# First full version of the DLRM tower in raw Bass: embedding gather, two CIN layers folded into triple products, and a three-layer MLP

A Trainium2 kernel in raw Bass, reviewed for correctness before it was run.

## The reference

~~~python
import numpy as np
import jax
import jax.numpy as jnp
def _softmax(x, axis=-1):
    return jax.nn.softmax(x, axis=axis)
def _gelu(x):
    return jax.nn.gelu(x, approximate=True)
def _silu(x):
    return jax.nn.silu(x)
def _sigmoid(x):
    return jax.nn.sigmoid(x)
def _layernorm(x, axis=-1, eps=1e-05):
    m = jnp.mean(x, axis=axis, keepdims=True)
    v = jnp.var(x, axis=axis, keepdims=True)
    return (x - m) / jnp.sqrt(v + eps)
def _scatter_add(tgt, idx, src, axis=0):
    return tgt.at[idx].add(src)
def _segment_sum(src, seg, n):
    return jax.ops.segment_sum(src, seg, n)
kernel_name = 'mk_dlrm_tower_d1_rec_r8_32f0d0'
def setup_inputs(seed: int=0):
    np.random.seed(seed)
    _w = jnp.asarray
    def _rec_inputs():
        import jax
        import jax.numpy as jnp
        _tk = jax.random.key(seed)
        dense_ctx = jax.random.normal(jax.random.fold_in(_tk, 190), (512, 16), jnp.float32)
        ids = jnp.stack([jax.random.randint(jax.random.fold_in(_tk, 200 + f), (512,), 0, v, jnp.int32) for f, v in enumerate([1250, 1250, 1000, 1000, 1000, 12500, 12500, 1250, 12500, 1000, 1000, 125000, 125000, 1250, 12500, 12500, 12500, 1000, 125000, 125000, 125000, 12500, 12500, 1000, 125000, 12500])], axis=1)
        tbl_0 = 0.05 * jax.random.normal(jax.random.fold_in(_tk, 500 + 0), (1250, 32), jnp.float32)
        tbl_1 = 0.05 * jax.random.normal(jax.random.fold_in(_tk, 500 + 1), (1250, 32), jnp.float32)
        tbl_2 = 0.05 * jax.random.normal(jax.random.fold_in(_tk, 500 + 2), (1000, 32), jnp.float32)
        tbl_3 = 0.05 * jax.random.normal(jax.random.fold_in(_tk, 500 + 3), (1000, 32), jnp.float32)
        tbl_4 = 0.05 * jax.random.normal(jax.random.fold_in(_tk, 500 + 4), (1000, 32), jnp.float32)
        tbl_5 = 0.05 * jax.random.normal(jax.random.fold_in(_tk, 500 + 5), (12500, 32), jnp.float32)
        tbl_6 = 0.05 * jax.random.normal(jax.random.fold_in(_tk, 500 + 6), (12500, 32), jnp.float32)
        tbl_7 = 0.05 * jax.random.normal(jax.random.fold_in(_tk, 500 + 7), (1250, 32), jnp.float32)
        tbl_8 = 0.05 * jax.random.normal(jax.random.fold_in(_tk, 500 + 8), (12500, 32), jnp.float32)
        tbl_9 = 0.05 * jax.random.normal(jax.random.fold_in(_tk, 500 + 9), (1000, 32), jnp.float32)
        tbl_10 = 0.05 * jax.random.normal(jax.random.fold_in(_tk, 500 + 10), (1000, 32), jnp.float32)
        tbl_11 = 0.05 * jax.random.normal(jax.random.fold_in(_tk, 500 + 11), (125000, 32), jnp.float32)
        tbl_12 = 0.05 * jax.random.normal(jax.random.fold_in(_tk, 500 + 12), (125000, 32), jnp.float32)
        tbl_13 = 0.05 * jax.random.normal(jax.random.fold_in(_tk, 500 + 13), (1250, 32), jnp.float32)
        tbl_14 = 0.05 * jax.random.normal(jax.random.fold_in(_tk, 500 + 14), (12500, 32), jnp.float32)
        tbl_15 = 0.05 * jax.random.normal(jax.random.fold_in(_tk, 500 + 15), (12500, 32), jnp.float32)
        tbl_16 = 0.05 * jax.random.normal(jax.random.fold_in(_tk, 500 + 16), (12500, 32), jnp.float32)
        tbl_17 = 0.05 * jax.random.normal(jax.random.fold_in(_tk, 500 + 17), (1000, 32), jnp.float32)
        tbl_18 = 0.05 * jax.random.normal(jax.random.fold_in(_tk, 500 + 18), (125000, 32), jnp.float32)
        tbl_19 = 0.05 * jax.random.normal(jax.random.fold_in(_tk, 500 + 19), (125000, 32), jnp.float32)
        tbl_20 = 0.05 * jax.random.normal(jax.random.fold_in(_tk, 500 + 20), (125000, 32), jnp.float32)
        tbl_21 = 0.05 * jax.random.normal(jax.random.fold_in(_tk, 500 + 21), (12500, 32), jnp.float32)
        tbl_22 = 0.05 * jax.random.normal(jax.random.fold_in(_tk, 500 + 22), (12500, 32), jnp.float32)
        tbl_23 = 0.05 * jax.random.normal(jax.random.fold_in(_tk, 500 + 23), (1000, 32), jnp.float32)
        tbl_24 = 0.05 * jax.random.normal(jax.random.fold_in(_tk, 500 + 24), (125000, 32), jnp.float32)
        tbl_25 = 0.05 * jax.random.normal(jax.random.fold_in(_tk, 500 + 25), (12500, 32), jnp.float32)
        _rk = jax.random.fold_in(_tk, 7)
        W_top1 = 0.0606339 * jax.random.normal(jax.random.fold_in(_tk, 801), (272, 512), jnp.float32)
        W_top2 = 0.0441942 * jax.random.normal(jax.random.fold_in(_tk, 802), (512, 256), jnp.float32)
        W_top3 = 0.0625 * jax.random.normal(jax.random.fold_in(_tk, 803), (256, 1), jnp.float32)
        b_top1 = jnp.zeros((512,), jnp.float32)
        b_top2 = jnp.zeros((256,), jnp.float32)
        return (dense_ctx, ids, tbl_0, tbl_1, tbl_2, tbl_3, tbl_4, tbl_5, tbl_6, tbl_7, tbl_8, tbl_9, tbl_10, tbl_11, tbl_12, tbl_13, tbl_14, tbl_15, tbl_16, tbl_17, tbl_18, tbl_19, tbl_20, tbl_21, tbl_22, tbl_23, tbl_24, tbl_25, W_top1, b_top1, W_top2, b_top2, W_top3)
    dense_ctx, ids, tbl_0, tbl_1, tbl_2, tbl_3, tbl_4, tbl_5, tbl_6, tbl_7, tbl_8, tbl_9, tbl_10, tbl_11, tbl_12, tbl_13, tbl_14, tbl_15, tbl_16, tbl_17, tbl_18, tbl_19, tbl_20, tbl_21, tbl_22, tbl_23, tbl_24, tbl_25, W_top1, b_top1, W_top2, b_top2, W_top3 = _rec_inputs()
    def _L0_rec_setup():
        import jax, jax.numpy as jnp
        import numpy as np
        M_FIELDS = 26
        H1 = 128
        H2 = 128
        BATCH = 256
        EMB_K = 32
        def _cin_layer(x_prev, x0, W, b):
            return jnp.einsum('bik,bjk,hij->bhk', x_prev, x0, W) + b[None, :, None]
        key = jax.random.key(seed)
        k0, k1, k2, k3, k4 = jax.random.split(key, 5)
        inputs = jax.random.normal(k0, (BATCH, M_FIELDS, EMB_K), dtype=jnp.float32)
        W1 = jax.random.normal(k1, (H1, M_FIELDS, M_FIELDS), dtype=jnp.float32) * 0.05
        b1 = jax.random.normal(k2, (H1,), dtype=jnp.float32) * 0.05
        W2 = jax.random.normal(k3, (H2, H1, M_FIELDS), dtype=jnp.float32) * 0.05
        b2 = jax.random.normal(k4, (H2,), dtype=jnp.float32) * 0.05
        return {'inputs': inputs, 'W1': W1, 'b1': b1, 'W2': W2, 'b2': b2}
    _L0_rec_all = _L0_rec_setup()
    _L0_rec_in = {k: v for k, v in _L0_rec_all.items() if k in ('W1', 'b1', 'W2', 'b2')}
    del _L0_rec_all
    return {'dense_ctx': dense_ctx, 'ids': ids, 'tbl_0': tbl_0, 'tbl_1': tbl_1, 'tbl_2': tbl_2, 'tbl_3': tbl_3, 'tbl_4': tbl_4, 'tbl_5': tbl_5, 'tbl_6': tbl_6, 'tbl_7': tbl_7, 'tbl_8': tbl_8, 'tbl_9': tbl_9, 'tbl_10': tbl_10, 'tbl_11': tbl_11, 'tbl_12': tbl_12, 'tbl_13': tbl_13, 'tbl_14': tbl_14, 'tbl_15': tbl_15, 'tbl_16': tbl_16, 'tbl_17': tbl_17, 'tbl_18': tbl_18, 'tbl_19': tbl_19, 'tbl_20': tbl_20, 'tbl_21': tbl_21, 'tbl_22': tbl_22, 'tbl_23': tbl_23, 'tbl_24': tbl_24, 'tbl_25': tbl_25, 'W_top1': W_top1, 'b_top1': b_top1, 'W_top2': W_top2, 'b_top2': b_top2, 'W_top3': W_top3, 'L0_rec_W1': _L0_rec_in['W1'], 'L0_rec_b1': _L0_rec_in['b1'], 'L0_rec_W2': _L0_rec_in['W2'], 'L0_rec_b2': _L0_rec_in['b2']}
def reference(dense_ctx, ids, tbl_0, tbl_1, tbl_2, tbl_3, tbl_4, tbl_5, tbl_6, tbl_7, tbl_8, tbl_9, tbl_10, tbl_11, tbl_12, tbl_13, tbl_14, tbl_15, tbl_16, tbl_17, tbl_18, tbl_19, tbl_20, tbl_21, tbl_22, tbl_23, tbl_24, tbl_25, W_top1, b_top1, W_top2, b_top2, W_top3, L0_rec_W1, L0_rec_b1, L0_rec_W2, L0_rec_b2):
    import jax
    import jax.numpy as jnp
    def _L0_rec_ref(inputs, W1, b1, W2, b2):
        import jax, jax.numpy as jnp
        import numpy as np
        M_FIELDS = 26
        H1 = 128
        H2 = 128
        BATCH = 256
        EMB_K = 32
        def _cin_layer(x_prev, x0, W, b):
            return jnp.einsum('bik,bjk,hij->bhk', x_prev, x0, W) + b[None, :, None]
        x1 = _cin_layer(inputs, inputs, W1, b1)
        x2 = _cin_layer(x1, inputs, W2, b2)
        res = jnp.concatenate([x1, x2], axis=1)
        return jnp.sum(res, axis=-1)
    e = jnp.stack([tbl_0[ids[:, 0]], tbl_1[ids[:, 1]], tbl_2[ids[:, 2]], tbl_3[ids[:, 3]], tbl_4[ids[:, 4]], tbl_5[ids[:, 5]], tbl_6[ids[:, 6]], tbl_7[ids[:, 7]], tbl_8[ids[:, 8]], tbl_9[ids[:, 9]], tbl_10[ids[:, 10]], tbl_11[ids[:, 11]], tbl_12[ids[:, 12]], tbl_13[ids[:, 13]], tbl_14[ids[:, 14]], tbl_15[ids[:, 15]], tbl_16[ids[:, 16]], tbl_17[ids[:, 17]], tbl_18[ids[:, 18]], tbl_19[ids[:, 19]], tbl_20[ids[:, 20]], tbl_21[ids[:, 21]], tbl_22[ids[:, 22]], tbl_23[ids[:, 23]], tbl_24[ids[:, 24]], tbl_25[ids[:, 25]]], axis=1)
    z = _L0_rec_ref(e, L0_rec_W1, L0_rec_b1, L0_rec_W2, L0_rec_b2)
    z = z.reshape(z.shape[0], -1)
    h = jnp.concatenate([z, dense_ctx], axis=1)
    h = jnp.maximum(h @ W_top1 + b_top1, 0.0)
    h = jnp.maximum(h @ W_top2 + b_top2, 0.0)
    y = h @ W_top3
    return y
_drawn_inputs = setup_inputs
def setup_inputs(seed=0):
    import zlib
    import numpy as np
    out = dict(_drawn_inputs(seed))
    spreads = {'b_top1': (0.0, 0.8), 'b_top2': (0.0, 0.8)}
    factors = {'tbl_0': 8.0,
     'tbl_1': 8.0,
     'tbl_2': 8.0,
     'tbl_3': 8.0,
     'tbl_4': 8.0,
     'tbl_5': 8.0,
     'tbl_6': 8.0,
     'tbl_7': 8.0,
     'tbl_8': 8.0,
     'tbl_9': 8.0,
     'tbl_10': 8.0,
     'tbl_11': 8.0,
     'tbl_12': 8.0,
     'tbl_13': 8.0,
     'tbl_14': 8.0,
     'tbl_15': 8.0,
     'tbl_16': 8.0,
     'tbl_17': 8.0,
     'tbl_18': 8.0,
     'tbl_19': 8.0,
     'tbl_20': 8.0,
     'tbl_21': 7.526,
     'tbl_22': 8.0,
     'tbl_23': 8.0,
     'tbl_24': 8.0,
     'tbl_25': 8.0,
     'L0_rec_W1': 8.0,
     'L0_rec_W2': 3.983,
     'dense_ctx': 6.003}
    for name, (base, spread) in spreads.items():
        noise = np.random.default_rng([zlib.crc32(name.encode()), seed]).standard_normal(out[name].shape)
        drawn = base * np.exp(spread * noise) if base else spread * noise
        out[name] = jnp.asarray(drawn.astype(out[name].dtype))
    for name, factor in factors.items():
        out[name] = (out[name] * factor).astype(out[name].dtype)
    return out
~~~

## The kernel

A first version; none has passed the check yet.

The kernel computes both CIN layers from sums over the embedding dimension of products of three fields. It folds W1 and W2 once into coefficients for ordered triples (i ≤ j ≤ l), so each block of 128 samples needs only pair products, a block-diagonal matmul and a weighting matmul. DVE 32×32 transposes put (quarter, k) on the partitions, and three chunks of pairs fit the 128 output partitions. Pool gathers, DVE pair products, PE matmuls and ScalarE evacuations of neighbouring blocks overlap under hand-written semaphores, and two rooms of SBUF are reused: `room_b` within weight preparation, and `room_a` between weight preparation and the main loop.

~~~python
from contextlib import ExitStack
import concourse.bass as bass
from concourse import mybir
F32 = mybir.dt.float32
I32 = mybir.dt.int32
ALU = mybir.AluOpType
ACT = mybir.ActivationFunctionType
P = 128
QUARTERS = 4
ROWS = P // QUARTERS
def tri(j):
    return j * (j + 1) // 2
def chunks_of_pairs(fields):
    cuts, j0, room = [], 0, P - 1
    for j in range(fields + 1):
        if j == fields or tri(j + 1) - tri(j0) > room:
            cuts.append((j0, j))
            j0, room = j, P
    return cuts
def dlrm_tower(nc, dense, ids, tables, W_top1, b_top1, W_top2, b_top2, W_top3, W1, b1, W2, b2, out):
    BATCH, ND = dense.shape
    NF = ids.shape[1]
    K = tables[0].shape[1]
    H = W1.shape[0]
    H1, H2 = W_top2.shape
    BLOCKS = BATCH // P
    assert H == P and K == P // QUARTERS and BATCH % P == 0 and H1 % P == 0 and H2 % P == 0
    M1, M2 = H1 // P, H2 // P
    HALF = NF // 2
    CH = chunks_of_pairs(NF)
    assert len(CH) == 3
    NCH = len(CH)
    PAIRS = [tri(b) - tri(a) + (c == 0) for c, (a, b) in enumerate(CH)]
    CONST = PAIRS[0] - 1
    LS = [NF + 1 - a for a, _ in CH]
    LOFF = [sum(LS[:c]) for c in range(NCH)]
    WIDE = [n * QUARTERS for n in LS]
    PER = [4, 8, 8]
    assert all(n * w <= 512 for n, w in zip(PER, WIDE))
    GROUPS = [ROWS // n for n in PER]
    GOFF = [sum(GROUPS[:c]) for c in range(NCH)]
    NG = sum(GROUPS)
    RING = 4
    CUTS = [0, HALF, NF - 3, NF]
    LOW = HALF * HALF
    FW = LOW + (NF - HALF) * NF + 1
    def pos(a, b):
        return a * HALF + b if a < HALF else LOW + (a - HALF) * NF + b
    with ExitStack() as ctx:
        def sb(name, shape, dt=F32):
            return ctx.enter_context(nc.sbuf_tensor(name, shape, dt))
        def bank(name):
            return ctx.enter_context(nc.psum_tensor(name, [P, 512], F32))
        def sem(name):
            return ctx.enter_context(nc.semaphore(name))
        idx = sb("idx", [P, BLOCKS, NF], I32)
        idx_now = sb("idx_now", [P, NF], I32)
        emb = sb("emb", [P, NF, K])
        embT = sb("embT", [P, ROWS, NF])
        diag = sb("diag", [P, ROWS, NF + 1, QUARTERS])
        pairs = [sb(f"pairs{c}", [P, ROWS, PAIRS[c]]) for c in range(NCH)]
        T = sb("T", [P, sum(LS), P])
        w1_nat = sb("w1_nat", [P, NF, NF])
        w1f = sb("w1f", [P, FW])
        F = sb("F", [P, NF, FW])
        room_a = sb("room_a", [P, sum(LS) * P])
        w2_nat = room_a[:, 0:H * NF].rearrange("p (i l) -> p i l", l=NF)
        w12 = room_a[:, :].rearrange("p (l h) -> p l h", h=P)
        TRI = sum(PAIRS[c] * LS[c] for c in range(NCH))
        room_b = sb("room_b", [P, max(TRI, NF * H)])
        w2t = room_b[:, 0:NF * H].rearrange("p (l h) -> p l h", h=H)
        toff = [sum(PAIRS[d] * LS[d] for d in range(c)) for c in range(NCH)]
        w12t = [room_b[:, toff[c]:toff[c] + PAIRS[c] * LS[c]].rearrange("p (l n) -> p l n", n=PAIRS[c])
                for c in range(NCH)]
        top1 = sb("top1", [P, 2, H1])
        top1d = sb("top1d", [ND + 1, H1])
        top2 = sb("top2", [P, M1, H2])
        top3 = sb("top3", [P, M2])
        b2_sb = sb("b2_sb", [P, 1])
        kb2 = sb("kb2", [P, 1])
        bt2 = sb("bt2", [P, M2])
        dense_nat = sb("dense_nat", [P, BLOCKS, ND + 1])
        denseT = sb("denseT", [ND + 1, BLOCKS, P])
        ident = sb("ident", [P, P])
        z = sb("z", [P, 2, P])
        h1 = sb("h1", [P, M1, P])
        h2 = sb("h2", [P, M2, P])
        y = sb("y", [1, P])
        ring = [bank(f"ring{n}") for n in range(RING)]
        z_ps = bank("z_ps")
        h1_ps = bank("h1_ps")
        h2_ps = bank("h2_ps")
        turn_ps = bank("turn_ps")
        y_ps = h2_ps[0:1, M2 * P:(M2 + 1) * P]
        s_ids = sem("s_ids")
        s_w1 = sem("s_w1")
        s_w2 = sem("s_w2")
        s_dense = sem("s_dense")
        s_top = sem("s_top")
        s_ident0 = sem("s_ident0")
        s_ident = sem("s_ident")
        s_idx = sem("s_idx")
        s_emb = [sem(f"s_emb{f}") for f in range(NF)]
        s_gone = sem("s_gone")
        s_set = sem("s_set")
        s_w1f0 = sem("s_w1f0")
        s_w1f = sem("s_w1f")
        s_turned = sem("s_turned")
        s_pairs = sem("s_pairs")
        s_fold = sem("s_fold")
        s_w12t = sem("s_w12t")
        s_kb2 = sem("s_kb2")
        s_diag = sem("s_diag")
        s_dT_ps = sem("s_dT_ps")
        s_dT = sem("s_dT")
        s_w2t_ps = sem("s_w2t_ps")
        s_w2t = sem("s_w2t")
        s_F_ps = sem("s_F_ps")
        s_F = sem("s_F")
        s_w12_ps = sem("s_w12_ps")
        s_w12 = sem("s_w12")
        s_T_ps = sem("s_T_ps")
        s_T = sem("s_T")
        s_z_ps = sem("s_z_ps")
        s_z = sem("s_z")
        s_h1_ps = sem("s_h1_ps")
        s_h1 = sem("s_h1")
        s_h2_ps = sem("s_h2_ps")
        s_h2 = sem("s_h2")
        s_y_ps = sem("s_y_ps")
        s_y = sem("s_y")
        s_out = sem("s_out")
        SLICES = [(c, n) for c in range(NCH) for n in range(LS[c])]
        W12_BATCHES = [SLICES[n:n + 4] for n in range(0, len(SLICES), 4)]
        W2_BATCHES = [range(n, min(n + 4, NF)) for n in range(0, NF, 4)]
        NTOP = 7
        block = ctx.enter_context(nc.Block())
        @block.sync
        def _(sp):
            sp.dma_start(idx[:, :, :], ids.rearrange("(q p) f -> p q f", p=P)).then_inc(s_ids, 16)
            sp.dma_start(w1_nat[:, :, :], W1).then_inc(s_w1, 16)
            sp.dma_start(w1f[:, FW - 1:FW], b1.rearrange("(p o) -> p o", o=1)).then_inc(s_w1, 16)
            sp.dma_start(room_a[0:P // 2, 0:H * NF], W2.rearrange("h i l -> h (i l)")[0:P // 2, :]).then_inc(s_w2, 16)
            sp.dma_start(dense_nat[:, :, 0:ND], dense.rearrange("(q p) d -> p q d", p=P)).then_inc(s_dense, 16)
            sp.dma_start(top1[:, :, :], W_top1[0:2 * P, :].rearrange("(c p) n -> p c n", p=P)).then_inc(s_top, 16)
            sp.dma_start(top1d[0:ND, :], W_top1[2 * P:2 * P + ND, :]).then_inc(s_top, 16)
            sp.dma_start(top1d[ND:ND + 1, :], b_top1.rearrange("(o n) -> o n", o=1)).then_inc(s_top, 16)
            sp.dma_start(top2[:, :, :], W_top2.rearrange("(c p) n -> p c n", p=P)).then_inc(s_top, 16)
            sp.dma_start(b2_sb[:, :], b2.rearrange("(p o) -> p o", o=1)).then_inc(s_top, 16)
            with nc.allow_non_contiguous_dma(reason="a few hundred words"):
                sp.dma_start(bt2[:, :], b_top2.rearrange("(c p) -> p c", p=P)).then_inc(s_top, 16)
                sp.dma_start(top3[:, :], W_top3.rearrange("(c p) o -> p (c o)", p=P)).then_inc(s_top, 16)
            with nc.sync.Fori(0, BLOCKS) as b:
                sp.wait_ge(s_y, b + 1)
                sp.dma_start(out[bass.ds(b * P, P), :].rearrange("p o -> o p"), y[:, :]).then_inc(s_out, 16)
            sp.wait_ge(s_out, 16 * BLOCKS)
        @block.gpsimd
        def _(pool):
            nc.gpsimd.memset(ident[:, :], 0.0).then_inc(s_ident0, 1)
            pool.wait_ge(s_ident0, 1)
            nc.gpsimd.affine_select(out=ident[:, :], in_=ident[:, :], compare_op=ALU.not_equal, fill=1.0, base=0,
                                    pattern=[[-1, P]], channel_multiplier=1).then_inc(s_ident, 1)
            pool.wait_ge(s_ids, 16)
            def gathers(b, later):
                if later:
                    for f in range(NF):
                        pool.wait_ge(s_emb[f], b * 16)
                nc.gpsimd.tensor_copy(idx_now[:, :], idx[:, b, :] if not later else
                                      idx[:, bass.ds(b, 1), :].rearrange("p o f -> p (o f)")).then_inc(s_idx, 1)
                pool.wait_ge(s_idx, b + 1)
                for f in range(NF):
                    if later:
                        pool.wait_ge(s_turned, b * NF - NF + f + 1)
                    nc.gpsimd.indirect_dma_start(emb[:, f, :], None, tables[f],
                                                 bass.IndirectOffsetOnAxis(ap=idx_now[:, f:f + 1], axis=0)
                                                 ).then_inc(s_emb[f], 16)
            gathers(0, False)
            with nc.gpsimd.Fori(1, BLOCKS) as b:
                gathers(b, True)
        @block.scalar
        def _(act):
            act.dma_start(room_a[P // 2:P, 0:H * NF], W2.rearrange("h i l -> h (i l)")[P // 2:P, :]).then_inc(s_w2, 16)
            act.wait_ge(s_dT_ps, 1)
            nc.scalar.copy(denseT[:, :, :].rearrange("p b (r q) -> p b q r", q=QUARTERS),
                           h1_ps[0:ND + 1, :].rearrange("p (b q r) -> p b q r", b=BLOCKS, q=QUARTERS)).then_inc(s_dT, 1)
            for n, batch in enumerate(W2_BATCHES):
                act.wait_ge(s_w2t_ps, n + 1)
                nc.scalar.copy(w2t[:, batch[0]:batch[-1] + 1, :],
                               ring[n % 2][:, 0:len(batch) * P].rearrange("p (l h) -> p l h", h=P)).then_inc(s_w2t, 1)
            for c in range(NF):
                act.wait_ge(s_F_ps, c + 1)
                nc.scalar.copy(F[:, c, :], ring[2 + c % 2][:, 0:FW]).then_inc(s_F, 1)
            act.wait_ge(s_top, 16 * NTOP)
            nc.scalar.mul(kb2[:, :], b2_sb[:, :], float(K)).then_inc(s_kb2, 1)
            def spread(b):
                for part in range(len(CUTS) - 1):
                    f0, f1 = CUTS[part], CUTS[part + 1]
                    act.wait_ge(s_turned, NF * b + f1)
                    for q in range(QUARTERS):
                        quarter = slice(q * ROWS, (q + 1) * ROWS)
                        last = nc.scalar.copy(diag[quarter, :, f0:f1, q], embT[quarter, :, f0:f1])
                    last.then_inc(s_diag, 1)
            def keep_T(b, c):
                for g in range(GROUPS[c]):
                    n = GOFF[c] + g
                    act.wait_ge(s_T_ps, NG * b + n + 1)
                    src = ring[n % RING][0:PAIRS[c], 0:PER[c] * WIDE[c]].rearrange(
                        "p (r l q) -> p l r q", r=PER[c], q=QUARTERS)
                    dst = T[0:PAIRS[c], LOFF[c]:LOFF[c] + LS[c],
                            g * PER[c] * QUARTERS:(g + 1) * PER[c] * QUARTERS].rearrange(
                        "p l (r q) -> p l r q", q=QUARTERS)
                    nc.scalar.copy(dst, src).then_inc(s_T, 1)
            def keep_z(b):
                act.wait_ge(s_z_ps, b + 1)
                nc.scalar.copy(z[:, 0, :], z_ps[:, 0:P])
                nc.scalar.activation(z[:, 1, :], z_ps[:, P:2 * P], ACT.Identity, bias=kb2[:, 0:1]).then_inc(s_z, 1)
            def relu1(b):
                act.wait_ge(s_h1_ps, b + 1)
                nc.scalar.activation(h1[:, :, :], h1_ps[:, 0:M1 * P].rearrange("p (m n) -> p m n", n=P),
                                     ACT.Relu).then_inc(s_h1, 1)
            def relu2(b):
                act.wait_ge(s_h2_ps, b + 1)
                for m in range(M2):
                    last = nc.scalar.activation(h2[:, m, :], h2_ps[:, m * P:(m + 1) * P], ACT.Relu, bias=bt2[:, m:m + 1])
                last.then_inc(s_h2, 1)
            def keep_y(b, later=True):
                act.wait_ge(s_y_ps, b + 1)
                if later:
                    act.wait_ge(s_out, 16 * b)
                nc.scalar.copy(y[:, :].rearrange("p (q r) -> p r q", q=QUARTERS),
                               y_ps.rearrange("p (r q) -> p r q", q=QUARTERS)).then_inc(s_y, 1)
            act.wait_ge(s_set, 1)
            spread(0)
            for c in range(NCH):
                keep_T(0, c)
            for n, batch in enumerate(W12_BATCHES):
                act.wait_ge(s_w12_ps, n + 1)
                nc.scalar.copy(w12[:, 4 * n:4 * n + len(batch), :],
                               (turn_ps if n % 2 else h1_ps)[:, 0:len(batch) * P].rearrange(
                                   "p (l h) -> p l h", h=P)).then_inc(s_w12, 1)
            act.wait_ge(s_kb2, 1)
            keep_z(0)
            spread(1)
            keep_T(1, 0)
            relu1(0)
            keep_T(1, 1)
            relu2(0)
            keep_T(1, 2)
            keep_y(0, False)
            with nc.scalar.Fori(1, BLOCKS - 1) as b:
                keep_z(b)
                spread(b + 1)
                keep_T(b + 1, 0)
                relu1(b)
                keep_T(b + 1, 1)
                relu2(b)
                keep_T(b + 1, 2)
                keep_y(b)
            keep_z(BLOCKS - 1)
            relu1(BLOCKS - 1)
            relu2(BLOCKS - 1)
            keep_y(BLOCKS - 1)
        @block.vector
        def _(dve):
            nc.vector.memset(diag[:, :, :, :], 0.0)
            nc.vector.memset(dense_nat[:, :, ND:ND + 1], 1.0)
            nc.vector.memset(pairs[0][:, :, CONST:CONST + 1], 1.0).then_inc(s_set, 1)
            dve.wait_ge(s_set, 1)
            for q in range(QUARTERS):
                last = nc.vector.memset(diag[q * ROWS:(q + 1) * ROWS, :, NF, q], 1.0)
            last.then_inc(s_set, 1)
            dve.wait_ge(s_w1, 32)
            low = w1f[:, 0:LOW].rearrange("p (a b) -> p a b", b=HALF)
            high = w1f[:, LOW:FW - 1].rearrange("p (a b) -> p a b", b=NF)
            turned = w1_nat[:, :, :].rearrange("p a b -> p b a")
            nc.vector.tensor_tensor(low, w1_nat[:, 0:HALF, 0:HALF], turned[:, 0:HALF, 0:HALF], ALU.add)
            nc.vector.tensor_tensor(high, w1_nat[:, HALF:NF, :], turned[:, HALF:NF, :], ALU.add).then_inc(s_w1f0, 1)
            flat = w1_nat[:, :, :].rearrange("p a b -> p (a b)")
            dve.wait_ge(s_w1f0, 1)
            nc.vector.tensor_copy(w1f[:, 0:LOW:HALF + 1], flat[:, 0:HALF * (NF + 1) - NF:NF + 1])
            nc.vector.tensor_copy(w1f[:, LOW + HALF:FW - 1:NF + 1],
                                  flat[:, HALF * (NF + 1):NF * NF:NF + 1]).then_inc(s_w1f, 1)
            def turn(b, f):
                dve.wait_ge(s_emb[f], 16 * (b + 1))
                nc.vector.transpose(embT[:, :, f], emb[:, f, :]).then_inc(s_turned, 1)
            def multiply(b, j):
                c = [n for n in range(NCH) if CH[n][0] <= j < CH[n][1]][0]
                at = tri(j) - tri(CH[c][0])
                dve.wait_ge(s_turned, NF * b + j + 1)
                last = nc.vector.tensor_tensor(pairs[c][:, :, at:at + j + 1], embT[:, :, 0:j + 1],
                                               embT[:, :, j:j + 1].to_broadcast([P, ROWS, j + 1]), ALU.mult)
                if j == CH[c][1] - 1:
                    last.then_inc(s_pairs, 1)
            def products(b, later):
                for f in range(NF + 1):
                    if f < NF:
                        if later and f in CUTS:
                            dve.wait_ge(s_diag, 3 * b - 2 + CUTS.index(f))
                        turn(b, f)
                    if f > 0:
                        for c in range(NCH):
                            if later and f - 1 == CH[c][0]:
                                dve.wait_ge(s_T_ps, NG * b - NG + GOFF[c] + GROUPS[c])
                        multiply(b, f - 1)
            products(0, False)
            dve.wait_ge(s_F, NF)
            for c in range(NCH):
                for j in range(*CH[c]):
                    j0 = CH[c][0]
                    at = tri(j) - tri(j0)
                    w = w12t[c]
                    nc.vector.tensor_copy(w[:, j - j0:NF - j0, at + j:at + j + 1], F[:, j:NF, pos(j, j):pos(j, j) + 1])
                    nc.vector.tensor_copy(w[:, NF - j0, at:at + j + 1], w1f[:, pos(j, 0):pos(j, j) + 1])
                    for l0, l1 in ((j, HALF), (max(j, HALF), NF)):
                        if j > 0 and l0 < l1:
                            step = pos(l0 + 1, 0) - pos(l0, 0) if l1 - l0 > 1 else 1
                            nc.vector.tensor_tensor(
                                w[:, l0 - j0:l1 - j0, at:at + j], F[:, l0:l1, pos(j, 0):pos(j, j)],
                                F[:, 0:j, pos(l0, j):pos(l1 - 1, j) + 1:step].rearrange("p i l -> p l i"), ALU.add)
            nc.vector.tensor_copy(w12t[0][:, 0:NF, CONST:CONST + 1], F[:, :, FW - 1:FW])
            nc.vector.tensor_copy(w12t[0][:, NF, CONST:CONST + 1], w1f[:, FW - 1:FW]).then_inc(s_fold, 1)
            dve.wait_ge(s_fold, 1)
            for c in range(NCH):
                for j in range(*CH[c]):
                    j0 = CH[c][0]
                    at = tri(j) - tri(j0)
                    w = w12t[c]
                    for l0, l1 in ((j + 1, HALF), (max(j + 1, HALF), NF)):
                        if l0 < l1:
                            step = NF if l0 >= HALF else HALF
                            rows = F[:, j, pos(l0, 0):pos(l1 - 1, 0) + step].rearrange("p (l i) -> p l i", i=step)
                            part = w[:, l0 - j0:l1 - j0, at:at + j + 1]
                            last = nc.vector.tensor_tensor(part, part, rows[:, :, 0:j + 1], ALU.add)
            last.then_inc(s_w12t, 1)
            with nc.vector.Fori(1, BLOCKS) as b:
                products(b, True)
        @block.tensor
        def _(pe):
            pe.wait_ge(s_ident, 1)
            pe.wait_ge(s_dense, 16)
            pe.wait_ge(s_set, 1)
            for b in range(BLOCKS):
                last = nc.tensor.transpose(h1_ps[0:ND + 1, b * P:(b + 1) * P], dense_nat[:, b, :], ident[:, :])
            last.then_inc(s_dT_ps, 1)
            pe.wait_ge(s_w2, 32)
            for n, batch in enumerate(W2_BATCHES):
                if n >= 2:
                    pe.wait_ge(s_w2t, n - 1)
                for l in batch:
                    last = nc.tensor.transpose(ring[n % 2][:, (l - batch[0]) * P:(l - batch[0] + 1) * P],
                                               w2_nat[:, :, l], ident[:, :])
                last.then_inc(s_w2t_ps, 1)
            pe.wait_ge(s_w1f, 1)
            for c in range(NF):
                pe.wait_ge(s_w2t, c // 4 + 1)
                if c >= 2:
                    pe.wait_ge(s_F, c - 1)
                nc.tensor.matmul(ring[2 + c % 2][:, 0:FW], w2t[:, c, :], w1f[:, :],
                                 start=True, stop=True).then_inc(s_F_ps, 1)
            def sums(b, c, first=False):
                pe.wait_ge(s_pairs, NCH * b + c + 1)
                if c == 0:
                    pe.wait_ge(s_diag, (len(CUTS) - 1) * (b + 1))
                for g in range(GROUPS[c]):
                    n = GOFF[c] + g
                    if not first or n >= RING:
                        pe.wait_ge(s_T, NG * b + n - RING + 1)
                    for i in range(PER[c]):
                        r = g * PER[c] + i
                        last = nc.tensor.matmul(
                            ring[n % RING][0:PAIRS[c], i * WIDE[c]:(i + 1) * WIDE[c]], pairs[c][:, r, :],
                            diag[:, r, CH[c][0]:NF + 1, :], start=True, stop=True)
                    last.then_inc(s_T_ps, 1)
            def weigh(b):
                for c in range(NCH):
                    pe.wait_ge(s_T, NG * b + GOFF[c] + GROUPS[c])
                    n = PAIRS[c]
                    at = LOFF[c] + LS[c] - 1
                    nc.tensor.matmul(z_ps[:, 0:P], w12[0:n, at, :], T[0:n, at, :], start=(c == 0), stop=(c == NCH - 1))
                for c in range(NCH):
                    n = PAIRS[c]
                    for at in range(LOFF[c], LOFF[c] + LS[c] - 1):
                        last = nc.tensor.matmul(z_ps[:, P:2 * P], w12[0:n, at, :], T[0:n, at, :],
                                                start=(at == 0), stop=(at == sum(LS) - 2))
                last.then_inc(s_z_ps, 1)
            def layer1(b, dense_block):
                pe.wait_ge(s_z, b + 1)
                for m in range(M1):
                    o = h1_ps[:, m * P:(m + 1) * P]
                    cols = slice(m * P, (m + 1) * P)
                    nc.tensor.matmul(o, top1d[:, cols], dense_block, start=True, stop=False)
                    nc.tensor.matmul(o, top1[:, 0, cols], z[:, 0, :], start=False, stop=False)
                    last = nc.tensor.matmul(o, top1[:, 1, cols], z[:, 1, :], start=False, stop=True)
                last.then_inc(s_h1_ps, 1)
            def layer2(b):
                pe.wait_ge(s_h1, b + 1)
                for m in range(M2):
                    for c in range(M1):
                        last = nc.tensor.matmul(h2_ps[:, m * P:(m + 1) * P], top2[:, c, m * P:(m + 1) * P], h1[:, c, :],
                                                start=(c == 0), stop=(c == M1 - 1))
                last.then_inc(s_h2_ps, 1)
            def layer3(b):
                pe.wait_ge(s_h2, b + 1)
                for m in range(M2):
                    last = nc.tensor.matmul(y_ps, top3[:, m:m + 1], h2[:, m, :], start=(m == 0), stop=(m == M2 - 1))
                last.then_inc(s_y_ps, 1)
            pe.wait_ge(s_F, NF)
            pe.wait_ge(s_set, 2)
            for c in range(NCH):
                sums(0, c, True)
            pe.wait_ge(s_w12t, 1)
            pe.wait_ge(s_dT, 1)
            for n, batch in enumerate(W12_BATCHES):
                if n >= 2:
                    pe.wait_ge(s_w12, n - 1)
                for i, (c, l) in enumerate(batch):
                    last = nc.tensor.transpose((turn_ps if n % 2 else h1_ps)[0:PAIRS[c], i * P:(i + 1) * P],
                                               w12t[c][:, l, :], ident[:, :])
                last.then_inc(s_w12_ps, 1)
            pe.wait_ge(s_w12, len(W12_BATCHES))
            pe.wait_ge(s_top, 16 * NTOP)
            with nc.tensor.Fori(0, BLOCKS - 1) as b:
                weigh(b)
                sums(b + 1, 0)
                layer1(b, denseT[:, bass.ds(b, 1), :].rearrange("p o n -> p (o n)"))
                sums(b + 1, 1)
                layer2(b)
                sums(b + 1, 2)
                layer3(b)
            weigh(BLOCKS - 1)
            layer1(BLOCKS - 1, denseT[:, BLOCKS - 1, :])
            layer2(BLOCKS - 1)
            layer3(BLOCKS - 1)
def kernel(**inputs):
    import numpy as np
    import concourse.bacc as bacc
    from concourse.bass_utils import run_bass_kernel_spmd as run
    nc = bacc.Bacc("TRN2", target_bir_lowering=False, num_devices=1)
    arrays, aps = {}, {}
    for name, value in inputs.items():
        a = np.ascontiguousarray(value)
        arrays[f"in_{name}"] = a
        aps[name] = nc.dram_tensor(f"in_{name}", a.shape, mybir.dt.from_np(a.dtype), kind="ExternalInput").ap()
    batch, fields = aps["ids"].shape
    out = nc.dram_tensor("out_y", (batch, 1), F32, kind="ExternalOutput").ap()
    dlrm_tower(nc, aps["dense_ctx"], aps["ids"], [aps[f"tbl_{f}"] for f in range(fields)],
               aps["W_top1"], aps["b_top1"], aps["W_top2"], aps["b_top2"], aps["W_top3"],
               aps["L0_rec_W1"], aps["L0_rec_b1"], aps["L0_rec_W2"], aps["L0_rec_b2"], out)
    return run(nc, [arrays], core_ids=[0]).results[0]["out_y"]
~~~

## The check

The check is the build for the chip, then a run in the instruction-level simulator with its race detector on. The run must end, and the outputs must be finite and agree with the reference within bounds. The ways it can end:

A. it passes
B. a data race: two accesses to the same memory (SBUF, PSUM or DRAM) that nothing orders, a PSUM bank conflict among them
C. a semaphore race: a wait that different increments can meet, or an increment or clear that is not ordered with a wait and can change what the wait sees
D. deadlock or hang: instructions wait on each other for ever, whether the build finds the cycle, the simulator stops, or the run times out
E. NaN or inf turns up in an output or on the way
F. wrong values: finite, but they differ from the reference by more than the check allows
G. a read of memory that was never written or still holds another tile's data, or an access out of bounds
H. the build refuses the kernel: no space, an operand or instruction that the hardware rules do not allow, or a check of the builder such as low-precision accumulation
I. the chip stops the program with an error

## The review, before the run

Sizes. The chunks are (0,15), (15,21), (21,26), so PAIRS = [121,111,120], LS = [27,12,6], FW = 508 and NG = 16. SBUF comes to about 208,700 bytes per partition. The Trainium skill's SBUF page gives about 208 KiB usable (212,992 bytes), so it fits with little to spare. PSUM uses exactly 8 banks, and there are 63 semaphores.

**room_b, least trusted.** `w12t` is a set of views of `room_b`, whose words 0–3327 hold `w2t` first. The overwrite is ordered: DVE waits `s_F, NF`, which follows every F matmul. Coverage is the problem.
- The first fold pass writes `w[:, j - j0:NF - j0, ...]` and the ranges `(j, HALF), (max(j, HALF), NF)`, so only l ≥ j, plus the l = NF slot.
- The second pass adds only for l ≥ j+1. Slots with j0 ≤ l < j are never written, and no memset touches `room_b`.
- The PE transpose reads whole slices, `w12t[c][:, l, :]`. `weigh` multiplies all `w12[0:n, at, :]` by `T[0:n, at, :]`.
- T is not zero there, because `sums` takes `diag[:, r, CH[c][0]:NF + 1, :]` for every pair of the chunk. These coefficients have to be zero.

Chunk 0 lies at words 0–3266, so its gaps hold stale `w2t`: finite but wrong. Chunk 1 starts at 3267. Its slice l = 15 has only pairs 0–15 written, and from pair 61 on (word 3328) the gap was never written by anything. Chunk 2 starts at 4599, and its slice l = 21 is unwritten from pair 22 on. Never-written bytes are NaN in the simulator. They pass through the transpose into PSUM, on the way to `w12`, `z_ps[:, P:2 * P]`, z and the MLP.

**w12 evacuation.** The transposes write `[0:PAIRS[c], ...]`, at most 121 partitions. The ScalarE copy reads `(turn_ps if n % 2 else h1_ps)[:, 0:len(batch) * P]`, all 128. Partitions 121–127 of both banks were never written; the dense transposes used only 17 partitions of `h1_ps`. `weigh` never uses those rows, but the copy reads NaN already at batch 0.

**Checked and safe.**
- Ring: `s_T ≥ NG*b + n - 3` frees bank n%4. The W2 and F phases use separate bank pairs, and `s_w2t` reaches 7 and `s_F` 26 before `sums` begins.
- embT: turn(b,f) waits `s_diag` 3b-2, 3b-1 and 3b at f = 0, 13 and 23. multiply waits `s_turned`, which covers the same-engine read-after-write.
- pairs: rewritten only after `s_T_ps` covers the previous block's chunk. The constant column 120 stays untouched.
- diag and T: spread(b+1) and keep_T(b+1) follow keep_z(b), which waits for weigh(b).
- emb and idx_now: refilled only after `s_turned` and all of `s_emb`.
- h2_ps and y_ps share a bank. layer3 waits `s_h2`; layer2(b+1) waits for relu1(b+1), which follows keep_y(b).
- y: keep_y waits `s_out, 16 * b`. `s_top` gets 7×16 and `s_w2` 2×16.
- Deadlock: in each trip the PE order weigh, sums, layer1, sums, layer2, sums, layer3 meets the ScalarE order keep_z, spread, keep_T, relu1, keep_T, relu2, keep_T, keep_y without a cycle.
- Accumulation groups in each bank run one after another, so a later start cannot clear an open sum.
- Index maths: pos(13,13) = 182 and pos(25,25) = 506 match the diagonal slices. Column order r*4+q agrees in T, denseT and the final y copy. K·b1 comes from the constant pair and K·b2 from `kb2`.

**Remaining doubts.** The build could refuse `"(c p) o -> p (c o)"`, the 3-D moving operand against a 2-D output, or the tight SBUF. Same-engine write-after-read on embT rests on program order.

The never-written slots make a pass implausible. The symptom should be NaN, unless the tool names the unwritten read itself.

A 0.02, B 0.05, C 0.02, D 0.03, E 0.50, F 0.06, G 0.24, H 0.07, I 0.01
Forecast: E.

## The result

The version read memory that it had not written, or went out of bounds.

~~~text
RuntimeError: Attempt to read data for psum tensor h1_ps (id: 6) accessed memory that's partially uninitialized
~~~

## The repair

A later version passed the same check. Against the failing version:

~~~diff
--- before.py
+++ after.py
@@ -41,6 +41,7 @@
     GOFF = [sum(GROUPS[:c]) for c in range(NCH)]
     NG = sum(GROUPS)
     RING = 4
+    PARTS = [0, NF // 3, 2 * NF // 3, NF]
     CUTS = [0, HALF, NF - 3, NF]
     LOW = HALF * HALF
     FW = LOW + (NF - HALF) * NF + 1
@@ -101,7 +102,7 @@
         s_ident = sem("s_ident")
         s_idx = sem("s_idx")
         s_emb = [sem(f"s_emb{f}") for f in range(NF)]
-        s_gone = sem("s_gone")
+        s_room = sem("s_room")
         s_set = sem("s_set")
         s_w1f0 = sem("s_w1f0")
         s_w1f = sem("s_w1f")
@@ -130,8 +131,7 @@
         s_y_ps = sem("s_y_ps")
         s_y = sem("s_y")
         s_out = sem("s_out")
-        SLICES = [(c, n) for c in range(NCH) for n in range(LS[c])]
-        W12_BATCHES = [SLICES[n:n + 4] for n in range(0, len(SLICES), 4)]
+        W12_BATCHES = [(c, range(n, min(n + 4, LS[c]))) for c in range(NCH) for n in range(0, LS[c], 4)]
         W2_BATCHES = [range(n, min(n + 4, NF)) for n in range(0, NF, 4)]
         NTOP = 7
         block = ctx.enter_context(nc.Block())
@@ -162,18 +162,21 @@
                                     pattern=[[-1, P]], channel_multiplier=1).then_inc(s_ident, 1)
             pool.wait_ge(s_ids, 16)
             def gathers(b, later):
-                if later:
-                    for f in range(NF):
-                        pool.wait_ge(s_emb[f], b * 16)
-                nc.gpsimd.tensor_copy(idx_now[:, :], idx[:, b, :] if not later else
-                                      idx[:, bass.ds(b, 1), :].rearrange("p o f -> p (o f)")).then_inc(s_idx, 1)
-                pool.wait_ge(s_idx, b + 1)
-                for f in range(NF):
+                for part in range(len(PARTS) - 1):
+                    f0, f1 = PARTS[part], PARTS[part + 1]
                     if later:
-                        pool.wait_ge(s_turned, b * NF - NF + f + 1)
-                    nc.gpsimd.indirect_dma_start(emb[:, f, :], None, tables[f],
-                                                 bass.IndirectOffsetOnAxis(ap=idx_now[:, f:f + 1], axis=0)
-                                                 ).then_inc(s_emb[f], 16)
+                        pool.wait_ge(s_turned, b * NF - NF + f1)
+                        pool.sem_inc(s_room, 1)
+                    ids_now = (idx[:, bass.ds(b, 1), f0:f1].rearrange("p o f -> p (o f)") if later
+                               else idx[:, b, f0:f1])
+                    nc.gpsimd.tensor_copy(idx_now[:, f0:f1], ids_now).then_inc(s_idx, 1)
+                    pool.wait_ge(s_idx, b * (len(PARTS) - 1) + part + 1)
+                    if later:
+                        pool.sem_inc(s_room, 1)
+                    for f in range(f0, f1):
+                        nc.gpsimd.indirect_dma_start(emb[:, f, :], None, tables[f],
+                                                     bass.IndirectOffsetOnAxis(ap=idx_now[:, f:f + 1], axis=0)
+                                                     ).then_inc(s_emb[f], 16)
             gathers(0, False)
             with nc.gpsimd.Fori(1, BLOCKS) as b:
                 gathers(b, True)
@@ -233,10 +236,10 @@
             spread(0)
             for c in range(NCH):
                 keep_T(0, c)
-            for n, batch in enumerate(W12_BATCHES):
+            for n, (c, ls) in enumerate(W12_BATCHES):
                 act.wait_ge(s_w12_ps, n + 1)
-                nc.scalar.copy(w12[:, 4 * n:4 * n + len(batch), :],
-                               (turn_ps if n % 2 else h1_ps)[:, 0:len(batch) * P].rearrange(
+                nc.scalar.copy(w12[0:PAIRS[c], LOFF[c] + ls[0]:LOFF[c] + ls[-1] + 1, :],
+                               (turn_ps if n % 2 else h1_ps)[0:PAIRS[c], 0:len(ls) * P].rearrange(
                                    "p (l h) -> p l h", h=P)).then_inc(s_w12, 1)
             act.wait_ge(s_kb2, 1)
             keep_z(0)
@@ -292,6 +295,8 @@
                 if j == CH[c][1] - 1:
                     last.then_inc(s_pairs, 1)
             def products(b, later):
+                if later:
+                    dve.wait_ge(s_pairs, NCH * b)
                 for f in range(NF + 1):
                     if f < NF:
                         if later and f in CUTS:
@@ -309,6 +314,8 @@
                     j0 = CH[c][0]
                     at = tri(j) - tri(j0)
                     w = w12t[c]
+                    if j > j0:
+                        nc.vector.memset(w[:, 0:j - j0, at:at + j + 1], 0.0)
                     nc.vector.tensor_copy(w[:, j - j0:NF - j0, at + j:at + j + 1], F[:, j:NF, pos(j, j):pos(j, j) + 1])
                     nc.vector.tensor_copy(w[:, NF - j0, at:at + j + 1], w1f[:, pos(j, 0):pos(j, j) + 1])
                     for l0, l1 in ((j, HALF), (max(j, HALF), NF)):
@@ -410,10 +417,10 @@
                 sums(0, c, True)
             pe.wait_ge(s_w12t, 1)
             pe.wait_ge(s_dT, 1)
-            for n, batch in enumerate(W12_BATCHES):
+            for n, (c, ls) in enumerate(W12_BATCHES):
                 if n >= 2:
                     pe.wait_ge(s_w12, n - 1)
-                for i, (c, l) in enumerate(batch):
+                for i, l in enumerate(ls):
                     last = nc.tensor.transpose((turn_ps if n % 2 else h1_ps)[0:PAIRS[c], i * P:(i + 1) * P],
                                                w12t[c][:, l, :], ident[:, :])
                 last.then_inc(s_w12_ps, 1)
~~~

## Which parts matter

Each of these was run through the same check:

- only the part of the repair at lines 236 to 239 (from `for n, batch in enumerate(W12_BATCHES):`) of the failing version: was refused by the build ("ValueError: too many values to unpack (expected 2) /   line 446, in kernel: dlrm_tower(nc, aps["dense_ctx"], aps["ids"], [aps[f"tbl_{f}"] for f in range(fields)], /   line 180, in dlrm_tower: @block.scalar")
- only the part of the repair at lines 312 to 416 (from `nc.vector.tensor_copy(w[:, j - j0:NF - j0, at + j:at + j + 1], F[:, j:`) of the failing version: was refused by the build ("ValueError: too many values to unpack (expected 2) /   line 448, in kernel: dlrm_tower(nc, aps["dense_ctx"], aps["ids"], [aps[f"tbl_{f}"] for f in range(fields)], /   line 339, in dlrm_tower: @block.tensor")
- the repair without its part at lines 133 to 176 (from `SLICES = [(c, n) for c in range(NCH) for n in range(LS[c])]`) of the failing version: was refused by the build ("ValueError: too many values to unpack (expected 2) /   line 451, in kernel: dlrm_tower(nc, aps["dense_ctx"], aps["ids"], [aps[f"tbl_{f}"] for f in range(fields)], /   line 181, in dlrm_tower: @block.scalar")
- the repair without its part at lines 236 to 239 (from `for n, batch in enumerate(W12_BATCHES):`) of the failing version: was refused by the build ("IndexError: slice (Some(44), Some(46), None) for dimension 1 is out of range [0, 45] for [128, 45, 128] /   line 453, in kernel: dlrm_tower(nc, aps["dense_ctx"], aps["ids"], [aps[f"tbl_{f}"] for f in range(fields)], /   line 183, in dlrm_tower: @block.scalar")
- the repair without its part at lines 295 to 295 (from `for f in range(NF + 1):`) of the failing version: failed with a data race ("RaceCondition: Single-core race (core 0) / WRITE(embT) without proper synchronization with prior op READ(embT) which is DVE instruction #265, but this WRITE is only synchronized with DVE instructions through #264. / Prior Instruction I-1080 : DVE TensorTensor wait:S[s_turned]>=R[DVE_tmp_1077] out=[dt.float32@pairs2_set+69:[[3840, 128], [120, 32], [1, 25]]] in=[dt.float32@embT_set:[[832, 128], [26, 32], [1, 25]], dt.float32@embT_set+24:[[832, 128], [26, 32], [0, 25]]] op=AluOpType.mult ")
- only the part of the repair at lines 44 to 44 (from `CUTS = [0, HALF, NF - 3, NF]`) of the failing version: read memory that it had not written, or went out of bounds, as before

## Why

**The fault.** ScalarE evacuates the weight transposes with

`nc.scalar.copy(w12[:, 4 * n:4 * n + len(batch), :], (turn_ps if n % 2 else h1_ps)[:, 0:len(batch) * P]...`

which reads all 128 partitions of the bank. The PE writes only `(turn_ps if n % 2 else h1_ps)[0:PAIRS[c], i * P:(i + 1) * P]`, and `PAIRS` is [121, 111, 120].

**How the message comes about.** Batch 0 has n = 0, so its bank is `h1_ps`, and its slices are l = 0–3 of chunk 0.
- Earlier the four dense transposes wrote `h1_ps[0:ND + 1, ...]`, that is rows 0–16 of all 512 columns.
- The four transposes of batch 0 then write rows 0–120 of the same columns.
- Nothing has written rows 121–127 (7 × 512 words) when `act.wait_ge(s_w12_ps, n + 1)` lets the copy go.

The other reads of `h1_ps` do not fit the message. The `denseT` copy takes only the 17 written rows, and `relu1` follows matmuls that write 128 rows. The gaps in `room_b` do not explain it either. Chunk 0 occupies words 0–3266, all written earlier as `w2t`. Words that nothing wrote first enter a transpose at slice 27, in batch 6.

**What removes it.** Three pieces work together:
- `W12_BATCHES` is grouped by chunk;
- the PE loop unpacks `(c, ls)`;
- the copy is bounded by `0:PAIRS[c]` on both sides.

The regrouping goes with the bound `0:PAIRS[c]`: two old batches held two chunks (slices 24–27 and 36–39), so that bound could not fit both. The pieces cannot be separated. The copy alone, or the DVE/PE part alone, was refused with "too many values to unpack". The repair without the copy part was refused because `44:46` runs past 45. This is a real cure, since the copy now reads only what was written. The extra rows were never used: `weigh` takes `w12[0:n, at, :]` with n = `PAIRS[c]`.

**Faults behind the first.**
- `nc.vector.memset(w[:, 0:j - j0, at:at + j + 1], 0.0)` fills the slots with l < j. Nothing wrote them as coefficients, although `weigh` multiplies them with nonzero sums. In chunk 0 they hold stale `w2t`. In chunk 1, slice l = 15 is unwritten from pair 61 (word 3328). By the arithmetic the memset is needed for right values; the repair without it alone was not run.
- `dve.wait_ge(s_pairs, NCH * b)` closes a race. Without it the check reported WRITE(embT) against an unsynchronized READ(embT). The reported output offset 69 = tri(24) − tri(21) and length 25 name the multiply for j = 24. Counting DVE instructions from one in the repaired code, block 1's turn of field 25 is #264, this multiply is #265 and the multiply for j = 25 is #266. The last one waits on `s_turned`, which covers only #264, so the first turns of block 2 are unordered with #265. Block 0 is covered by the `s_fold` wait between the blocks. The failing version has the same turns, multiplies and waits in `products`, without that `s_pairs` wait.

**What is not settled.** `PARTS` alone left the failure as before. The gather rewrite shares its part with `W12_BATCHES`, so no run tells whether it was needed. No printed line waits on `s_room`, which takes the place of the unused `s_gone`. The row fix with neither the memset nor the `s_pairs` wait was not run.

## On a chip

The read that was reported should do no harm: by the Trainium skill's page "PSUM — Partial Sum Buffer" PSUM simply keeps what was left there, and by the code rows 121–127 of `w12` are never used. The unfilled slots of `room_b` behind it would do harm by the code, since `weigh` would multiply leftover words into z. For the `embT` overlap nothing shown settles whether the chip goes wrong.

## The review in hindsight

The review named the failing read exactly: "Partitions 121–127 of both banks were never written", and "the copy reads NaN already at batch 0". It still chose E and gave G 0.24. The step that went wrong is "The symptom should be NaN, unless the tool names the unwritten read itself". It expected NaN to be what the check reports, and it put `room_b` first.

Code order argued the other way. Batch 0's copy comes six batches before any never-written word of `room_b` is transposed, and its NaN rows are never used by `weigh`. The first event was therefore a bare read of unwritten PSUM with no path to the output, and G suits that better.

The `room_b` arithmetic was right and matches the memset in the repair.

The review also listed `embT` as safe. It is right that "multiply waits `s_turned`, which covers the same-engine read-after-write", but the write-after-read between blocks stood only among the remaining doubts, as resting on "program order". From block 1 to block 2 no DVE wait covers the multiply for j = 24 before the next turn, and a run of the repair without the `s_pairs` wait reported that race.

## What to carry to other kernels

When a matmul or transpose writes fewer than 128 output partitions, bound the PSUM evacuation by the same row count, and keep outputs of different row counts out of one shared copy. A packed table that is only partly filled needs its gaps zeroed if the consumer multiplies whole slices. In raw Bass, check write-after-read on one engine such as DVE across loop trips as well: the race detector wants a wait or an explicit drain that covers the last reader, and program order did not satisfy it here. When several faults are found, order them by execution to see which one the check meets first.
